# A change to a kernel

A Trainium2 kernel in raw Bass. Each change is traced through the code before it is run; then its result is given, and at the end why.

## The inputs

From the reference program:

~~~python
kernel_name = 'mk_early_fusion_d1_tok_img512_r4_20bc75'
~~~

The reference program's inputs, by name, type and shape:

~~~text
x: float32 [128, 3, 224, 224]
txt: float32 [128, 77, 128]
L0_tok_W: float32 [128, 2352]
L0_tok_b: float32 [128]
L0_tok_class_token: float32 [1, 128]
L0_tok_pos_embed: float32 [65, 128]
L0_attn_Wq: float32 [128, 128]
L0_attn_Wk: float32 [128, 128]
L0_attn_Wv: float32 [128, 128]
L0_attn_Wr: float32 [128, 128]
L0_attn_alpha: float32 [128]
L0_attn_beta: float32 [128]
L0_ffn_Wq: float32 [1024, 128]
L0_ffn_bq: float32 [1024]
L0_ffn_keys: float32 [8, 2, 128, 64]
L0_ffn_w_down_embed: float32 [16384, 128]
L0_ffn_w_up_embed: float32 [16384, 128]
~~~

## The kernel

This version passes the check below. Parts that the changes do not touch are left out, as marked.

~~~python
from contextlib import ExitStack
import concourse.bass as bass
from concourse import mybir
F32 = mybir.dt.float32
U32 = mybir.dt.uint32
ALU = mybir.AluOpType
ACT = mybir.ActivationFunctionType
AX = mybir.AxisListType
P = 128
D = 128
GRID, PATCH, CH = 8, 28, 3
IMG = GRID * PATCH
# ... lines 13 to 15 left out
N_POS = N_IMG_TOK + N_TXT
# ... lines 17 to 28 left out
BANK = 512
HEADS, TOPK, EXP = 8, 8, 128
PAIRS = [(0, 1, 8), (1, 1, 4), (2, 2, 2), (4, 4, 1)]
N_CAND = sum(ni * nj for _, ni, nj in PAIRS)
ROW = 2 * D
GELU_C = 0.7978845608028654
GELU_K = 0.044715
def group_size(g):
    return N_POS - GRP * g if isinstance(g, int) and g == N_GRP - 1 else GRP
def run_skewed(eng, count, stages):
    deepest = max(lag for lag, _ in stages)
    def step(s, parity_of_step, pair):
        for lag, fn in stages:
            if isinstance(s, int):
                if 0 <= s - lag < count:
                    fn(s - lag, (s - lag) % BUFS, (s - lag) // BUFS)
            else:
                parity = (parity_of_step - lag) % BUFS
                fn(s - lag, parity, pair - (lag + parity - parity_of_step) // BUFS)
    first = -(-deepest // BUFS) * BUFS
    last = first + (count - 1 - first) // BUFS * BUFS
    for s in range(first):
        step(s, None, None)
    with eng.Fori(first // BUFS, last // BUFS) as pair:
# ... lines 53 to 58 left out
def wait_at_gate(eng, sem, value, gate):
    eng.wait_ge(sem, value)
    eng.sem_inc(gate, 1)
def new_semaphores(nc, ctx, prefix, names):
    return [ctx.enter_context(nc.semaphore(f"{prefix}_{n}")) for n in names.split()]
# ... lines 64 to 69 left out
def build_embed(nc, m, x, txt, tok_wT, tok_b, cls, pos, attn_w, alpha, beta, wqT, bq, keysT):
    with ExitStack() as ctx:
# ... lines 72 to 90 left out
        acc = m.ps[:, 0:2, :]
        tp = m.ps[0:KC, 2:2 + 2 * T_RING, :]
# ... lines 93 to 109 left out
        def _(act):
# ... lines 111 to 118 left out
            for half in range(2):
                act.dma_start(m.keys[64 * half:64 * half + 64, :, EXP * half:EXP * half + EXP],
                              keysT[64 * half:64 * half + 64]).then_inc(weights_in, 16)
            act.sem_inc(act_copied, T_RING)
# ... lines 123 to 131 left out
        def _(pool):
# ... lines 133 to 138 left out
            pool.iota(m.count[:, :], pattern=[[1, EXP]], base=0, channel_multiplier=0,
                      allow_small_or_imprecise_dtypes=True)
        @block.tensor
        def _(pe):
            pe.sem_inc(transposed, X_CREDIT)
            pe.sem_inc(chunk_done, T_RING)
# ... lines 145 to 175 left out
        def _(dve):
            dve.sem_inc(sorted_, X_RING)
            dve.sem_inc(dve_copied, T_RING)
            dve.sem_inc(acc_read, 1)
            dve.wait_ge(const_in, 16 * (N_CONST + 2))
            dve.tensor_tensor(m.h[:, 0, :], clsb, posb[:, 0, :], ALU.mult).then_inc(cls_made, 1)
            with dve.Fori(0, GRID) as gy:
# ... lines 183 to 193 left out
                for b in range(2):
                    at = gy * GRID + (1 + HALF * b)
                    last = dve.tensor_tensor(m.h[:, bass.ds(at, HALF), :], blocks_of(acc[:, b, :], HALF),
                                             posb[:, bass.ds(at, HALF), :], ALU.mult)
                last.then_inc(acc_read, 1)
def reciprocal_deviations(nc, dve, act, m, step, root_done, variances_ready):
# ... lines 200 to 205 left out
    dve.tensor_scalar(t[:, :], var, EPS, None, ALU.add).then_inc(step, 1)
# ... lines 207 to 209 left out
    dve.tensor_tensor(t[:, :], t[:, :], m.rstd[:, :], ALU.mult).then_inc(step, 1)
    dve.wait_ge(step, variances_ready + 3)
    dve.tensor_tensor(t[:, :], t[:, :], m.rstd[:, :], ALU.mult).then_inc(step, 1)
    dve.wait_ge(step, variances_ready + 4)
    dve.tensor_scalar(t[:, :], t[:, :], -0.5, 1.5, ALU.mult, ALU.add).then_inc(step, 1)
    dve.wait_ge(step, variances_ready + 5)
    dve.tensor_tensor(m.rstd[:, :], m.rstd[:, :], t[:, :], ALU.mult).then_inc(step, 1)
    dve.wait_ge(step, variances_ready + 6)
def group_statistics(dve, m, at, n, step, before, gate):
    dve.sem_inc(gate, 1)
    for j in range(n):
        last = dve.bn_stats(m.bn6[:, j, :], m.h[:, at + j, :])
# ... lines 222 to 224 left out
        last = dve.bn_aggr(m.bn2[:, j, :], m.bn6[:, j, :])
# ... lines 226 to 228 left out
def build_statistics(nc, m):
    with ExitStack() as ctx:
# ... lines 231 to 233 left out
        def _(dve):
            dve.tensor_scalar(m.alphab[:, :], m.alphab[:, :], SCALE, None, ALU.mult)
            dve.tensor_scalar(m.betab[:, :], m.betab[:, :], SCALE, None, ALU.mult)
# ... lines 237 to 260 left out
def softmax_stages(nc, m, b, sems, r_bank, total):
# ... lines 262 to 271 left out
    def divide(pool):
        def fn(g, p, pair):
# ... lines 274 to 276 left out
            pool.tensor_tensor(w, w, bcast_last(b.rec[p][:, 0:n], D), ALU.mult).then_inc(divided, 1)
        return fn
    def sum_up(pe):
        def fn(g, p, pair):
            n = group_size(g)
            pe.wait_ge(divided, g + 1)
            pe.matmul(total[:, 0:n * D], m.ident[:, :], b.w[p][:, 0:n * D], start=isinstance(g, int) and g == 0,
                      stop=isinstance(g, int) and g == N_GRP - 1, skip_group_check=True).then_inc(summed, 1)
        return fn
    return exps, divide, sum_up
def build_query(nc, m):
    b = Softmax(m)
    with ExitStack() as ctx:
# ... lines 290 to 293 left out
        turn = [m.ps[:, p, :] for p in range(BUFS)]
        q = [m.ps[:, 2 + p, :] for p in range(BUFS)]
        total = m.ps[:, 4, :]
# ... lines 297 to 299 left out
        def _(pool):
            def norm(g, p, pair):
# ... lines 302 to 307 left out
                pool.tensor_tensor(x, x, m.rstd[:, bass.ds(at, n)].unsqueeze(2).to_broadcast([P, n, D]),
                                   ALU.mult).then_inc(normed, 1)
            run_skewed(pool, N_GRP, [(0, norm), (2, divide(pool))])
        @block.sync
        def _(sp):
            for p in range(BUFS):
                sp.sem_inc(saved[p], 16)
# ... lines 315 to 322 left out
        def _(act):
            act.sem_inc(copied, BUFS)
            act.sem_inc(exped, BUFS)
# ... lines 326 to 333 left out
        def _(pe):
            pe.sem_inc(turned, BUFS)
            pe.sem_inc(projected, BUFS)
            pe.sem_inc(summed, BUFS)
# ... lines 338 to 352 left out
        def _(dve):
            dve.sem_inc(logits, BUFS)
            dve.sem_inc(weighed, BUFS)
            def logit(g, p, pair):
# ... lines 357 to 360 left out
                dve.tensor_tensor(s, blocks_of(q[p][:, 0:n * D], n), bcast_mid(m.alphab[:, :], n), ALU.mult).then_inc(step, 1)
                dve.wait_ge(step, g + 1)
                dve.tensor_reduce(b.neg_max[p][:, 0:n], s, AX.X, ALU.max, negate=True).then_inc(logits, 1)
            def weigh(g, p, pair):
# ... lines 365 to 370 left out
                dve.tensor_tensor(hg, hg, q_g, ALU.add)
                dve.tensor_tensor(b.w[p][:, 0:n * D], b.e[p][:, 0:n * D], q[p][:, 0:n * D], ALU.mult).then_inc(weighed, 1)
            run_skewed(dve, N_GRP, [(0, logit), (1, weigh)])
            dve.wait_ge(summed, N_GRP + BUFS)
            dve.tensor_reduce(m.gq[:, :], total.rearrange("p (n d) -> p d n", d=D), AX.X, ALU.add).then_inc(done, 1)
def build_key(nc, m):
    b = Softmax(m)
    with ExitStack() as ctx:
# ... lines 379 to 381 left out
        k = [m.ps[:, p, :] for p in range(BUFS)]
        total = m.ps[:, 2, :]
# ... lines 384 to 393 left out
        def _(pe):
            pe.sem_inc(k_ready, BUFS)
            pe.sem_inc(summed, BUFS)
# ... lines 397 to 405 left out
        def _(act):
            act.sem_inc(exped, BUFS)
# ... lines 408 to 412 left out
        def _(dve):
            dve.sem_inc(r_ready, BUFS)
            dve.sem_inc(logits, BUFS)
            dve.sem_inc(weighed, BUFS)
            def logit(g, p, pair):
# ... lines 418 to 422 left out
                dve.tensor_tensor(r, blocks_of(k[p][:, 0:n * D], n), bcast_mid(m.gq[:, :], n), ALU.mult).then_inc(r_ready, 1)
                dve.wait_ge(r_ready, g + 1 + BUFS)
                dve.tensor_tensor(s, r, bcast_mid(m.betab[:, :], n), ALU.mult).then_inc(step, 1)
                dve.wait_ge(step, g + 1)
                dve.tensor_reduce(b.neg_max[p][:, 0:n], s, AX.X, ALU.max, negate=True).then_inc(logits, 1)
            def weigh(g, p, pair):
# ... lines 429 to 432 left out
                dve.tensor_tensor(b.w[p][:, 0:n * D], b.e[p][:, 0:n * D], b.r[p][:, 0:n * D], ALU.mult).then_inc(weighed, 1)
            run_skewed(dve, N_GRP, [(0, logit), (1, weigh)])
            dve.wait_ge(summed, N_GRP + BUFS)
            dve.tensor_reduce(m.gk[:, :], total.rearrange("p (n d) -> p d n", d=D), AX.X, ALU.add).then_inc(done, 1)
def build_value(nc, m, hmid):
    with ExitStack() as ctx:
        (stored, gate, gk_turned, gk_copied, v_ready, kv_ready, o_ready, step, added, root_done) = new_semaphores(
            nc, ctx, "v", "stored gate gk_turned gk_copied v_ready kv_ready o_ready step added root_done")
        v = [m.ps[:, p, :] for p in range(BUFS)]
        out = [m.ps[:, 2 + p, :] for p in range(BUFS)]
        gk_ps = m.ps[:, 4, 0:P]
# ... lines 444 to 455 left out
        def _(pe):
            pe.sem_inc(v_ready, BUFS)
            pe.sem_inc(o_ready, BUFS)
# ... lines 459 to 473 left out
        def _(dve):
            dve.sem_inc(kv_ready, BUFS)
            dve.sem_inc(added, BUFS)
# ... lines 477 to 479 left out
            def times_key(g, p, pair):
# ... lines 481 to 483 left out
                dve.tensor_tensor(blocks_of(kv[p][:, 0:n * D], n), blocks_of(v[p][:, 0:n * D], n),
                                  bcast_mid(gkT, n), ALU.mult).then_inc(kv_ready, 1)
            def add(g, p, pair):
# ... lines 487 to 489 left out
                dve.tensor_tensor(hg, hg, blocks_of(out[p][:, 0:n * D], n), ALU.add).then_inc(added, 1)
                dve.wait_ge(added, g + 1 + BUFS)
                group_statistics(dve, m, g * GRP, n, step, g * 3, gate)
            run_skewed(dve, N_GRP, [(0, times_key), (2, add)])
# ... lines 494 to 497 left out
GATHERED = 3
ROUND_POS = GATHERED + 1
ROUNDS = N_POS // ROUND_POS
TAIL_POS = N_POS - ROUNDS * ROUND_POS
STEPS = GATHERED * HEADS
PREP = dict(norm=0, top_a=2, top_b=3, pairs=4, index=5)
DENSE_PREP = dict(norm=3, top_a=5, top_b=6, pairs=7)
HALF_HEADS = HEADS // 2
CHUNK_BLOCKS = 8
BANK_BLOCKS = BANK // P
CHUNK_RING = 4
TABLE_CHUNKS = EXP // CHUNK_BLOCKS
ROUND_CHUNKS = 2 * TABLE_CHUNKS
S_BANKS = EXP // BANK_BLOCKS
HOT = 4
ITEMS = P // (2 * HOT)
DOWN_AT = {0: 3, 1: 3, 2: 3, 3: 3, 4: 2, 5: 2}
ITEMS_AT = {**dict.fromkeys(range(6, 12), 2), **dict.fromkeys(range(12, 16), 1)}
UP_AT = dict.fromkeys(range(16, 24), 2)
FIRST_ITEM_STEP = min(ITEMS_AT)
def share(table, at):
    before = sum(n for s, n in table.items() if s < at)
    return list(range(before, before + table.get(at, 0)))
assert sum(DOWN_AT.values()) == sum(UP_AT.values()) == TABLE_CHUNKS and sum(ITEMS_AT.values()) == ITEMS
class Window:
    def __init__(self, r, buf, dense=True, first=False, last=False):
        self.r, self.buf, self.dense, self.first = r, buf, dense, first
        self.tile = r * GATHERED + buf
        self.pos = r * ROUND_POS + buf
        self.next_buf = (buf + 1) % GATHERED
        self.next_round = r + 1 if buf == GATHERED - 1 else r
        self.next_pos = self.next_round * ROUND_POS + self.next_buf
        self.prep = r * ROUND_POS + (2 + buf)
# ... lines 531 to 536 stand in the diff
    with eng.Fori(1, ROUNDS - 1) as r:
        for buf in range(GATHERED):
            run(Window(r, buf))
    for buf in range(GATHERED):
        run(Window(ROUNDS - 1, buf, last=True))
    for buf in range(TAIL_POS):
        run(Window(ROUNDS, buf, dense=False))
def build_experts(nc, m, table, down_t, up_t, hmid, out):
    with ExitStack() as ctx:
        (xn_made, x_turned, x_copied, q_made, q_biased, scored, keys_step, picked, weight_in,
         weights_exped, found) = new_semaphores(
            nc, ctx, "p", "xn_made x_turned x_copied q_made q_biased scored keys_step picked weight_in "
            "weights_exped found")
        (dots, gelu_in, tanhed, valued, diag_made, rows_used, gathering, sum_read, dve_gate) = new_semaphores(
            nc, ctx, "g", "dots gelu_in tanhed valued diag_made rows_used gathering sum_read dve_gate")
        rows_in = [ctx.enter_context(nc.semaphore(f"g_rows_in{h}")) for h in range(HEADS)]
        (split_step, split_made, split_turned, coef_made, hot_made, hot_scaled, g_made, v_done, s_made,
         s_taken, up_used, dense_read) = new_semaphores(
            nc, ctx, "d", "split_step split_made split_turned coef_made hot_made hot_scaled g_made v_done s_made "
            "s_taken up_used dense_read")
        chunk_in = [ctx.enter_context(nc.semaphore(f"d_chunk_in{i}")) for i in range(CHUNK_RING)]
        h_in = [ctx.enter_context(nc.semaphore(f"h_in{b}")) for b in range(GATHERED)]
        h_stored = [ctx.enter_context(nc.semaphore(f"h_stored{b}")) for b in range(GATHERED)]
        dense_in, dense_res_in, dense_stored = new_semaphores(nc, ctx, "h", "dense_in dense_res_in dense_stored")
        n_rows, n_v, n_ring = HEADS * TOPK * ROW, EXP * P, CHUNK_RING * CHUNK_BLOCKS * P
        assert n_rows + n_v + n_ring <= BIG
        rows = m.big[:, 0:n_rows].rearrange("p (s r) -> p s r", r=ROW)
        v = m.big[:, n_rows:n_rows + n_v].rearrange("p (b t) -> p b t", t=P)
        ring = m.big[:, n_rows + n_v:n_rows + n_v + n_ring].rearrange(
            "p (c b k) -> p c b k", c=CHUNK_RING, b=CHUNK_BLOCKS)
        o = 0
# ... lines 568 to 573 left out
        xn = [take(D) for _ in range(GATHERED + 1)]
# ... lines 575 to 577 left out
        best = take(2 * HEADS * TOPK)
        best_no = take(2 * HEADS * TOPK, U32)
        cand = take(HEADS * N_CAND)
        cand_expert = take(HEADS * N_CAND)
        top = take(HEADS * TOPK)
        top_no = take(HEADS * TOPK, U32)
        hit = take(HEADS * TOPK * N_CAND)
        expert = take(HEADS * TOPK)
        experts = [take(HEADS * TOPK, U32) for _ in range(GATHERED + 1)]
        wexp = take(HEADS * TOPK)
        wsum = take(HEADS)
        weight = [take(HEADS * TOPK) for _ in range(GATHERED + 1)]
        h_buf = [take(D) for _ in range(GATHERED)]
        dot = take(HEADS * TOPK)
        square = take(TOPK)
        gin = take(2 * TOPK)
        th = take(2 * TOPK)
        half_xw = take(2 * TOPK)
        value = take(2 * TOPK)
        diag = take(2 * TOPK * P)
        dense_h = take(D)
        dense_res = take(D)
        e1_no = take(HEADS * TOPK, U32)
        e2_no = take(HEADS * TOPK, U32)
        split = take(3 * P).rearrange("p (c n k) -> p c n k", c=3, n=2)
        coef = take(3 * P // 2).rearrange("p (c t) -> p c t", c=3)
        hot1 = [take(HOT * EXP) for _ in range(2)]
        hot2 = [take(HOT * EXP) for _ in range(2)]
        hot2w = [take(HOT * EXP) for _ in range(2)]
        x_ps = m.ps[:, 0, 0:P]
        split_ps = m.ps[:, 0, P:4 * P].rearrange("p (c t) -> p c t", c=3)
        q_ps = m.ps[:, 1, :].rearrange("p (h i) -> p h i", i=P)
        s_ps = m.ps[:, 2:4, :].rearrange("p b (h e) -> p (b h) e", e=EXP)
# ... lines 611 to 617 stand in the diff
        def _(sp):
            def stream(r):
                for c in range(ROUND_CHUNKS):
                    src = down_t if c < TABLE_CHUNKS else up_t
                    at = c % TABLE_CHUNKS * CHUNK_BLOCKS * P
                    old = c - CHUNK_RING
                    if 0 <= old < TABLE_CHUNKS:
                        sp.wait_ge(s_made, r * S_BANKS + (old + 1) * (CHUNK_BLOCKS // BANK_BLOCKS))
                    else:
                        old = c if old < 0 else old - TABLE_CHUNKS + CHUNK_RING
                        sp.wait_ge(up_used, r * TABLE_CHUNKS + (old + 1))
                    sp.dma_start(ring[:, c % CHUNK_RING].rearrange("p b k -> p (b k)"),
                                 src[:, at:at + CHUNK_BLOCKS * P]).then_inc(chunk_in[c % CHUNK_RING], 16)
            with sp.Fori(0, ROUNDS) as r:
                stream(r)
        @block.gpsimd
        def _(pool):
            def gather(w):
                wait_at_gate(pool, found, w.tile + 1, gathering)
                for head in range(HEADS):
                    wait_at_gate(pool, rows_used, w.tile * HEADS + (head + 1), gathering)
                    for k in range(head * TOPK, (head + 1) * TOPK):
                        pool.indirect_dma_start(out=rows[:, k, :], out_offset=None, in_=table,
                                                in_offset=bass.IndirectOffsetOnAxis(
                                                    ap=experts[w.buf][:, k:k + 1], axis=0)).then_inc(rows_in[head], 16)
            windows(pool, gather)
        @block.scalar
        def _(act):
            def copy_turned(q, to):
                act.wait_ge(x_turned, q + 1)
                nc.scalar.activation(to, x_ps, ACT.Copy).then_inc(x_copied, 1)
            def bias_queries(q, half):
                act.wait_ge(q_made, q * 2 + (half + 1))
                act.wait_ge(scored, q * 2 + (half + 1))
                for i in range(HALF_HEADS):
                    head = half * HALF_HEADS + i
                    last = nc.scalar.activation(qT[:, head * P:(head + 1) * P], q_ps[:, i, :], ACT.Identity,
                                                bias=m.bq[:, head:head + 1])
                last.then_inc(q_biased, 1)
            def exp_weights(q):
                act.wait_ge(weight_in, q + 1)
                nc.scalar.activation(wexp, wexp, ACT.Exp).then_inc(weights_exped, 1)
            def load(b, pos):
                act.dma_start(h_buf[b], hmid[:, pos, :]).then_inc(h_in[b], 16)
            def store_and_load(w, head):
# ... lines 663 to 678 stand in the diff
                if w.buf == 1 and head == 4 and w.dense and not (isinstance(w.r, int) and w.r == ROUNDS - 1):
                    act.wait_ge(xn_made, w.prep)
                    act.dma_start(dense_h, hmid[:, w.pos + (ROUND_POS + GATHERED - 1), :]).then_inc(dense_in, 16)
            def take_scores(w, c):
                for b in range(c * CHUNK_BLOCKS // BANK_BLOCKS, (c + 1) * CHUNK_BLOCKS // BANK_BLOCKS):
                    act.wait_ge(s_made, w.r * S_BANKS + (b + 1))
                    nc.scalar.activation(v[:, b * BANK_BLOCKS:(b + 1) * BANK_BLOCKS, :], work_ps[b % 2][:, :, :],
                                         ACT.Gelu_apprx_tanh).then_inc(s_taken, 1)
            def scale_hot(w, c):
                act.wait_ge(hot_made, w.r * ITEMS + (c + 1))
                for i in range(HOT):
                    t = c * HOT + i
# ... lines 691 to 703 stand in the diff
                                                scale=value[:, i:i + 1])
                last.then_inc(diag_made, 1)
            def run(w):
                for head in range(HEADS):
                    at = w.buf * HEADS + head
                    if w.prep is not None and head == PREP["norm"]:
                        copy_turned(w.prep, xT)
                    if w.dense_prep is not None and head == DENSE_PREP["norm"]:
                        copy_turned(w.dense_prep, dense_xT)
                    down, items = (share(DOWN_AT, at), share(ITEMS_AT, at)) if w.dense else ([], [])
                    for c in down[:1]:
                        take_scores(w, c)
                    if items and items[0] == 0:
                        scale_hot(w, 0)
# ... lines 718 to 724 stand in the diff
                        if c + 1 < ITEMS:
                            scale_hot(w, c + 1)
                    for prep, when in ((w.prep, PREP), (w.dense_prep, DENSE_PREP)):
                        if prep is None:
                            continue
                        if head == when["norm"]:
                            bias_queries(prep, 0)
                        if head == when["norm"] + 1:
                            bias_queries(prep, 1)
                        if head == when["pairs"]:
                            exp_weights(prep)
                    store_and_load(w, head)
            act.sem_inc(diag_made, DIAG_CREDIT)
            act.sem_inc(s_taken, S_CREDIT)
            for b in range(GATHERED):
                load(b, b)
            act.dma_start(dense_h, hmid[:, GATHERED, :]).then_inc(dense_in, 16)
            for q, to in enumerate((xT, dense_xT)):
                copy_turned(q, to)
                bias_queries(q, 0)
# ... lines 745 to 751 stand in the diff
            act.wait_ge(dense_stored, 16 * ROUNDS)
        @block.tensor
        def _(pe):
            pe.sem_inc(scored, 2)
            pe.sem_inc(rows_used, ROWS_CREDIT)
            pe.sem_inc(up_used, CHUNK_RING)
            def turn(q, b):
                pe.wait_ge(xn_made, q + 1)
                pe.transpose(x_ps, xn[b], m.ident[:, :]).then_inc(x_turned, 1)
            def query(q, half, xT_of):
                pe.wait_ge(x_copied, q + 1)
                pe.wait_ge(q_biased, q * 2 + half) if not (isinstance(q, int) and q * 2 + half == 0) else None
                for i in range(HALF_HEADS):
                    head = half * HALF_HEADS + i
                    last = pe.matmul(q_ps[:, i, :], m.wqT[:, head * P:(head + 1) * P], xT_of, start=True, stop=True)
                last.then_inc(q_made, 1)
            def score(q, half):
                pe.wait_ge(q_biased, q * 2 + (half + 1))
                pe.wait_ge(picked, q * 2 + (half + 1))
                for i in range(HALF_HEADS):
                    head = half * HALF_HEADS + i
                    last = pe.matmul(s_ps[:, 2 * i:2 * i + 2, :], qT[:, head * P:(head + 1) * P],
                                     m.keys[:, head, :], start=True, stop=True)
                last.then_inc(scored, 1)
            def dense_down(w, c):
                pe.wait_ge(chunk_in[c % CHUNK_RING], w.r * (16 * ROUND_CHUNKS // CHUNK_RING) + 16 * (c // CHUNK_RING + 1))
                for b in range(CHUNK_BLOCKS):
                    bank, col = divmod(c * CHUNK_BLOCKS + b, BANK_BLOCKS)
                    if col == 0:
                        pe.wait_ge(s_taken, w.r * S_BANKS + (bank + 1))
                    last = pe.matmul(work_ps[bank % 2][:, col, :], ring[:, c % CHUNK_RING, b, :], dense_xT, start=True, stop=True)
                    if col == BANK_BLOCKS - 1:
# ... lines 784 to 801 stand in the diff
                for b in range(CHUNK_BLOCKS):
                    block_no = c * CHUNK_BLOCKS + b
# ... lines 804 to 813 stand in the diff
                                     start=(head == 0 and k == 0), stop=(head == HEADS - 1 and k == TOPK - 1),
                                     skip_group_check=True)
                last.then_inc(rows_used, 1)
            def run(w):
                for head in range(HEADS):
                    at = w.buf * HEADS + head
                    preps = [(q, when, b, xt) for q, when, b, xt in (
                        (w.prep, PREP, w.next_buf, xT), (w.dense_prep, DENSE_PREP, GATHERED, dense_xT)) if q is not None]
                    for q, when, b, xt in preps:
                        if head == when["norm"]:
                            turn(q, b)
                        if head == when["norm"] + 1:
                            score(q, 0)
                            query(q, 1, xt)
                    if w.dense:
                        if at == 1:
                            pe.wait_ge(split_made, w.r + 1)
                            for i in range(3):
                                last = pe.transpose(split_ps[:, i, :], split[:, i].rearrange("p n k -> p (n k)"), m.ident[:, :])
                            last.then_inc(split_turned, 1)
                        for c in share(DOWN_AT, at):
                            dense_down(w, c)
                        for c in share(ITEMS_AT, at)[:1]:
# ... lines 837 to 843 stand in the diff
                    for q, when, b, xt in preps:
                        if head == when["norm"]:
                            query(q, 0, xt)
                        if head == when["top_a"]:
                            score(q, 1)
            for q, b, xt in ((0, 0, xT), (1, GATHERED, dense_xT)):
                turn(q, b)
                query(q, 0, xt)
                score(q, 0)
# ... lines 853 to 864 stand in the diff
            def best_keys(q, half):
                wait_at_gate(dve, scored, q * 2 + (half + 3), dve_gate)
                at = half * HALF_HEADS * 2
                for i in range(2 * HALF_HEADS):
                    last = dve.max(best[:, (at + i) * TOPK:(at + i + 1) * TOPK], s_ps[:, i, :])
                last.then_inc(keys_step, 1)
                wait_at_gate(dve, keys_step, q * KEYS_STEPS + (half + 1), dve_gate)
                for i in range(2 * HALF_HEADS):
                    j = slice((at + i) * TOPK, (at + i + 1) * TOPK)
                    last = dve.max_index(best_no[:, j], best[:, j], s_ps[:, i, :])
                last.then_inc(picked, 1)
            def best_pairs(q):
                dve.wait_ge(picked, q * 2 + 3)
                sc = best.rearrange("p (h c r) -> p h c r", c=2, r=TOPK)
                no = best_no.rearrange("p (h c r) -> p h c r", c=2, r=TOPK)
                sums = cand.rearrange("p (h c) -> p h c", c=N_CAND)
                numbers = cand_expert.rearrange("p (h c) -> p h c", c=N_CAND)
                at = 0
                for i0, ni, nj in PAIRS:
                    for i in range(i0, i0 + ni) if nj > 1 else [i0]:
                        w = nj if nj > 1 else ni
                        shape = [P, HEADS, w]
                        rank = slice(i, i + 1) if nj > 1 else slice(i0, i0 + ni)
                        dve.tensor_tensor(sums[:, :, at:at + w], sc[:, :, 0, rank].to_broadcast(shape),
                                          sc[:, :, 1, 0:nj].to_broadcast(shape), ALU.add)
                        last = dve.scalar_tensor_tensor(
                            out=numbers[:, :, at:at + w], in0=no[:, :, 0, rank].to_broadcast(shape), scalar=float(EXP),
                            in1=no[:, :, 1, 0:nj].to_broadcast(shape), op0=ALU.mult, op1=ALU.add)
                        at += w
                last.then_inc(keys_step, 1)
# ... lines 895 to 905 left out
            def expert_numbers(q, b, signal):
# ... lines 907 to 912 left out
                dve.tensor_tensor(by_head, by_head,
                                  cand_expert.rearrange("p (h c) -> p h c", c=N_CAND).unsqueeze(2)
                                  .to_broadcast([P, HEADS, TOPK, N_CAND]), ALU.mult).then_inc(keys_step, 1)
                dve.wait_ge(keys_step, q * KEYS_STEPS + 6)
                dve.tensor_reduce(expert, hits, AX.X, ALU.add).then_inc(keys_step, 1)
                dve.wait_ge(keys_step, q * KEYS_STEPS + 7)
                dve.tensor_copy(experts[b], expert).then_inc(signal, 1)
                dve.wait_ge(weights_exped, q + 1)
                w = wexp.rearrange("p (h r) -> p h r", r=TOPK)
                dve.tensor_reduce(wsum, w, AX.X, ALU.add).then_inc(keys_step, 1)
                dve.wait_ge(keys_step, q * KEYS_STEPS + 8)
                dve.reciprocal(wsum, wsum).then_inc(keys_step, 1)
                dve.wait_ge(keys_step, q * KEYS_STEPS + 9)
                return dve.tensor_tensor(weight[b].rearrange("p (h r) -> p h r", r=TOPK), w, bcast_last(wsum, TOPK), ALU.mult)
            def split_pairs(w):
                expert_numbers(w.dense_q, GATHERED, split_step).then_inc(split_step, 1)
                dve.wait_ge(split_step, w.r * 3 + 2)
                number = experts[GATHERED]
                dve.tensor_scalar(e1_no, number, EXP.bit_length() - 1, None, ALU.logical_shift_right)
                dve.tensor_scalar(e2_no, number, EXP - 1, None, ALU.bitwise_and).then_inc(split_step, 1)
                dve.wait_ge(split_step, w.r * 3 + 3)
                dve.tensor_copy(split[:, 0], bcast_mid(e1_no, 2))
                dve.tensor_copy(split[:, 1], bcast_mid(e2_no, 2))
                dve.tensor_copy(split[:, 2], bcast_mid(weight[GATHERED], 2)).then_inc(split_made, 1)
            def take_coef(w):
                dve.wait_ge(split_turned, w.r + 1)
                for side in range(2):
                    part = slice(P // 2 * side, P // 2 * (side + 1))
                    last = dve.tensor_copy(coef[part], split_ps[part, :, P // 2 * side:P // 2 * (side + 1)])
                last.then_inc(coef_made, 1)
            def make_hot(w, c):
                if c == 0:
                    dve.wait_ge(coef_made, w.r + 1)
                for hot, row in ((hot1, 0), (hot2, 1)):
                    last = dve.tensor_tensor(blocks_of(hot[c % 2], HOT), bcast_mid(m.count[:, :], HOT),
# ... lines 948 to 961 stand in the diff
                weigh_values(w, c)
            def down(w, head):
                x = dot[:, head * TOPK:(head + 1) * TOPK]
                pair = slice((head % 2) * TOPK, (head % 2 + 1) * TOPK)
                dve.wait_ge(rows_in[head], w.tile * (16 * TOPK) + 16 * TOPK)
                for k in range(TOPK):
                    row = rows[:, head * TOPK + k, 0:D]
                    last = dve.tensor_tensor_reduce(row, row, xn[w.buf], 1.0, 0.0, ALU.mult, ALU.add, x[:, k:k + 1])
                last.then_inc(dots, 1)
                dve.wait_ge(dots, w.tile * (2 * HEADS) + (2 * head + 1))
                dve.tensor_tensor(square, x, x, ALU.mult).then_inc(dots, 1)
                dve.scalar_tensor_tensor(out=half_xw[:, pair], in0=x, scalar=0.5,
                                         in1=weight[w.buf][:, head * TOPK:(head + 1) * TOPK], op0=ALU.mult, op1=ALU.mult)
# ... lines 975 to 986 stand in the diff
                    items = share(ITEMS_AT, at) if w.dense else []
                    if w.prep is not None and head == PREP["norm"]:
                        dve.wait_ge(h_in[w.next_buf], w.next_round * 16 + 16)
                        normalise(h_buf[w.next_buf], w.next_pos, w.next_buf)
                    if w.dense_prep is not None and head == DENSE_PREP["norm"]:
                        dve.wait_ge(dense_in, w.r * 16 + 32)
                        normalise(dense_h, w.r * ROUND_POS + (ROUND_POS + GATHERED), GATHERED)
# ... lines 994 to 999 stand in the diff
                    if w.dense and at == 2:
                        take_coef(w)
                    if w.prep is not None:
                        if head == PREP["top_a"]:
                            best_keys(w.prep, 0)
                        if head == PREP["top_b"]:
                            best_keys(w.prep, 1)
                        if head == PREP["pairs"]:
                            best_pairs(w.prep)
                        if head == PREP["index"]:
                            expert_numbers(w.prep, w.next_buf, found)
                    if w.dense_prep is not None:
                        if head == DENSE_PREP["top_a"]:
                            best_keys(w.dense_prep, 0)
                        if head == DENSE_PREP["top_b"]:
                            best_keys(w.dense_prep, 1)
                        if head == DENSE_PREP["pairs"]:
# ... lines 1017 to 1031 stand in the diff
            best_keys(0, 1)
            best_pairs(0)
            expert_numbers(0, 0, found)
            dve.wait_ge(dense_in, 16)
            normalise(dense_h, GATHERED, GATHERED)
            best_keys(1, 0)
# ... lines 1038 to 1043 stand in the diff
          down_t, up_t, out):
    hmid = nc.dram_tensor("hmid", (P, N_POS, D), F32, kind="Internal").ap()
    m = Core()
    with ExitStack() as ctx:
        def sb(name, shape):
            return ctx.enter_context(nc.sbuf_tensor(name, shape, F32))
        m.big = sb("big", [P, BIG])
        m.scratch = sb("scratch", [P, SCRATCH])
        m.h = m.big[:, 0:N_POS * D].rearrange("p (n d) -> p n d", d=D)
        m.work = m.big[:, N_POS * D:2 * N_POS * D]
        top = SCRATCH
        def keep(n):
            nonlocal top
            top -= n
            return m.scratch[:, top:top + n]
        m.attn_w = keep(4 * D).rearrange("p (n d) -> p n d", d=D)
        m.alphab, m.betab, m.gq, m.gk = (keep(D) for _ in range(4))
        m.newton = keep(N_POS)
        m.bn6 = keep(GRP * 6).rearrange("p (n k) -> p n k", k=6)
        m.bn2 = keep(GRP * 2).rearrange("p (n k) -> p n k", k=2)
        m.small = top
        m.ident = sb("ident", [P, P])
        m.wqT = sb("wqT", [P, HEADS * P])
        m.bq = sb("bq", [P, HEADS])
        m.keys = sb("keys", [P, HEADS, 2 * EXP])
        m.count = sb("count", [P, EXP])
        m.stat = sb("stat", [P, N_POS, 2])
        m.rstd = sb("rstd", [P, N_POS])
        m.ps = ctx.enter_context(nc.psum_tensor("ps", [P, 8, BANK], F32))
        build_embed(nc, m, x, txt, tok_wT, tok_b, cls, pos, [wq, wk, wv, wr], alpha, beta, ffn_wqT, ffn_bq, keysT)
        build_statistics(nc, m)
# ... lines 1075 to 1078 left out
def kernel(**inputs):
# ... lines 1080 to 1084 left out
    data = {
# ... lines 1086 to 1092 left out
        "keysT": a["L0_ffn_keys"].transpose(1, 3, 0, 2).reshape(P, HEADS, EXP),
        "table": np.concatenate([down, up], axis=1),
        "down_t": down.reshape(EXP, EXP, D).transpose(2, 1, 0).reshape(D, EXP * EXP),
        "up_t": up.reshape(EXP, EXP * D),
# ... lines 1097 to 1102 left out
    build(nc, *aps.values(), out)
    r = run_bass_kernel_spmd(nc, [{f"in_{k}": v for k, v in data.items()}], core_ids=[0])
    return r.results[0]["out_h"]
~~~

## The check

Each version is built for the chip and then run in the instruction-level simulator with its race detector on. The run must end, and the outputs must be finite and agree with the reference within bounds. A version can fail by a data race, a semaphore race, a deadlock, NaN or inf, wrong values, a read of memory that it has not written, or a refusal by the build. The simulator fills memory that was never written with NaN and refuses most reads of bytes that still belong to an earlier tile.

## Change 1, to the kernel above

~~~diff
--- before.py
+++ after.py
@@ -531,6 +531,13 @@
         self.dense_prep = None if last or not dense or buf < GATHERED - 1 else r * ROUND_POS + (ROUND_POS + 1)
         if not dense:
             self.prep = r * ROUND_POS + (1 + buf) if buf < TAIL_POS - 1 else None
+def earlier(w, head, lag):
+    if w.first and w.buf == 0 and head < lag:
+        return None
+    return w.tile - int(head < lag), (w.buf - int(head < lag)) % GATHERED, (head - lag) % HEADS, w.tile * HEADS + (head - lag)
+def last_step(lag):
+    tile = ROUNDS * GATHERED + TAIL_POS - 1
+    return tile, TAIL_POS - 1, HEADS - 1 - lag, tile * HEADS + HEADS - 1 - lag
 def windows(eng, run):
     for buf in range(GATHERED):
         run(Window(0, buf, first=True))
@@ -611,7 +618,7 @@
         up_ps = m.ps[:, 4, 0:D]
         dense_ps = m.ps[:, 5, 0:D]
         work_ps = [m.ps[:, 6 + b, :].rearrange("p (n k) -> p n k", k=P) for b in range(2)]
-        S_CREDIT, ROWS_CREDIT, DIAG_CREDIT = 2, HEADS, 2
+        S_CREDIT, ROWS_CREDIT, DIAG_CREDIT, V_CREDIT, SUM_CREDIT = 2, HEADS, 2, 2, 1
         KEYS_STEPS = 9
         block = ctx.enter_context(nc.Block())
         @block.sync
@@ -663,16 +670,16 @@
                 b = (w.buf - 1) % GATHERED
                 r = w.r if w.buf else w.r - 1
                 if not (w.first and w.buf == 0):
-                    if head == 1:
-                        act.wait_ge(sum_read, w.tile + 1)
+                    if head == 4:
+                        act.wait_ge(sum_read, w.tile + SUM_CREDIT)
                         act.dma_start(out[:, w.pos - 1 if w.buf else w.pos - 2, :], h_buf[b]).then_inc(h_stored[b], 16)
-                    if head == 3 and w.dense and not (isinstance(r, int) and r == ROUNDS - 1 and b >= TAIL_POS):
+                    if head == 6 and w.dense and not (isinstance(r, int) and r == ROUNDS - 1 and b >= TAIL_POS):
                         act.wait_ge(h_stored[b], r * 16 + 16)
                         load(b, (r + 1) * ROUND_POS + b)
-                if w.buf == 0 and head == 2 and not w.first:
+                if w.buf == 0 and head == 3 and not w.first:
                     act.wait_ge(dense_read, w.r + 1)
                     act.dma_start(out[:, w.pos - 1, :], dense_res).then_inc(dense_stored, 16)
-                if w.buf == 0 and head == 4 and w.dense:
+                if w.buf == 0 and head == 6 and w.dense:
                     if not w.first:
                         act.wait_ge(dense_stored, w.r * 16)
                     act.dma_start(dense_res, hmid[:, w.pos + GATHERED, :]).then_inc(dense_res_in, 16)
@@ -691,13 +698,15 @@
                     last = nc.scalar.activation(hot2w[c % 2][:, i * EXP:(i + 1) * EXP], hot2[c % 2][:, i * EXP:(i + 1) * EXP],
                                                 ACT.Copy, scale=coef[:, 2, t:t + 1])
                 last.then_inc(hot_scaled, 1)
-            def head_values(w, head):
+            def tanh(w, head):
                 k = head % 2
                 act.wait_ge(gelu_in, w.tile * HEADS + (head + 1))
                 nc.scalar.activation(th[:, k * TOPK:(k + 1) * TOPK], gin[:, k * TOPK:(k + 1) * TOPK], ACT.Tanh,
                                      scale=GELU_C * GELU_K).then_inc(tanhed, 1)
-                act.wait_ge(valued, w.tile * HEADS + (head + 1))
-                act.wait_ge(rows_used, w.tile * HEADS + (head - 1 + ROWS_CREDIT))
+            def diagonals(tile, b, head, s):
+                k = head % 2
+                act.wait_ge(valued, s + 1)
+                act.wait_ge(rows_used, s + (ROWS_CREDIT - 1))
                 for k8 in range(TOPK):
                     i = k * TOPK + k8
                     last = nc.scalar.activation(diag[:, i * P:(i + 1) * P], m.ident[:, :], ACT.Copy,
@@ -718,7 +727,9 @@
                     for c in items[:1]:
                         if c + 1 < ITEMS:
                             scale_hot(w, c + 1)
-                    head_values(w, head)
+                    tanh(w, head)
+                    if earlier(w, head, 1):
+                        diagonals(*earlier(w, head, 1))
                     for c in down[1:]:
                         take_scores(w, c)
                     for c in items[1:]:
@@ -745,7 +756,8 @@
                 bias_queries(q, 1)
                 exp_weights(q)
             windows(act, run)
-            act.wait_ge(sum_read, ROUNDS * GATHERED + TAIL_POS + 1)
+            diagonals(*last_step(0))
+            act.wait_ge(sum_read, ROUNDS * GATHERED + TAIL_POS + SUM_CREDIT)
             act.dma_start(out[:, N_POS - 1, :], h_buf[TAIL_POS - 1]).then_inc(h_stored[TAIL_POS - 1], 16)
             for b in range(GATHERED):
                 act.wait_ge(h_stored[b], 16 * (ROUNDS + (1 if b < TAIL_POS else 0)))
@@ -784,18 +796,18 @@
                         last.then_inc(s_made, 1)
             def lay_out(w, c):
                 pe.wait_ge(hot_scaled, w.r * ITEMS + (c + 1))
-                pe.wait_ge(v_done, w.r * ITEMS + (c + 1))
                 if c == 0:
                     pe.wait_ge(s_taken, w.r * S_BANKS + (S_BANKS + S_CREDIT))
-                for i in range(HOT):
-                    for side in range(2):
-                        part = slice(P // 2 * side, P // 2 * (side + 1))
+                for side in range(2):
+                    pe.wait_ge(v_done, w.r * (2 * ITEMS) + (2 * c + side + 1))
+                    part = slice(P // 2 * side, P // 2 * (side + 1))
+                    for i in range(HOT):
                         last = pe.matmul(work_ps[side][:, i, :], hot1[c % 2][part, i * EXP:(i + 1) * EXP],
                                          hot2w[c % 2][part, i * EXP:(i + 1) * EXP], start=True, stop=True)
-                last.then_inc(g_made, 1)
+                    last.then_inc(g_made, 1)
             def dense_up(w, c):
                 if c == 0:
-                    pe.wait_ge(v_done, w.r * ITEMS + (ITEMS + 1))
+                    pe.wait_ge(v_done, w.r * (2 * ITEMS) + (2 * ITEMS + V_CREDIT))
                     pe.wait_ge(dense_read, w.r + 1)
                 n = TABLE_CHUNKS + c
                 pe.wait_ge(chunk_in[n % CHUNK_RING], w.r * (16 * ROUND_CHUNKS // CHUNK_RING) + 16 * (n // CHUNK_RING + 1))
@@ -804,10 +816,10 @@
                     last = pe.matmul(dense_ps, v[:, block_no, :], ring[:, n % CHUNK_RING, b, :],
                                      start=(block_no == 0), stop=(block_no == EXP - 1), skip_group_check=True)
                 last.then_inc(up_used, 1)
-            def head_sum(w, head):
+            def head_sum(tile, b, head, s):
                 if head == 0:
-                    pe.wait_ge(sum_read, w.tile + 1)
-                pe.wait_ge(diag_made, w.tile * HEADS + (head + 1 + DIAG_CREDIT))
+                    pe.wait_ge(sum_read, tile + SUM_CREDIT)
+                pe.wait_ge(diag_made, s + (1 + DIAG_CREDIT))
                 for k in range(TOPK):
                     i = (head % 2) * TOPK + k
                     last = pe.matmul(up_ps, diag[:, i * P:(i + 1) * P], rows[:, head * TOPK + k, D:ROW],
@@ -837,7 +849,8 @@
                             lay_out(w, c)
                         for c in share(UP_AT, at):
                             dense_up(w, c)
-                    head_sum(w, head)
+                    if earlier(w, head, 2):
+                        head_sum(*earlier(w, head, 2))
                     if w.dense:
                         for c in share(ITEMS_AT, at)[1:]:
                             lay_out(w, c)
@@ -853,12 +866,14 @@
                 query(q, 1, xt)
                 score(q, 1)
             windows(pe, run)
+            head_sum(*last_step(1))
+            head_sum(*last_step(0))
         @block.vector
         def _(dve):
             dve.sem_inc(picked, 1)
-            dve.sem_inc(sum_read, 1)
+            dve.sem_inc(sum_read, SUM_CREDIT)
             dve.sem_inc(dense_read, 1)
-            dve.sem_inc(v_done, 1)
+            dve.sem_inc(v_done, V_CREDIT)
             def normalise(h, pos, b):
                 dve.tensor_scalar(xn[b], h, m.stat[:, pos, 0:1], m.rstd[:, bass.ds(pos, 1)],
                                   ALU.subtract, ALU.mult).then_inc(xn_made, 1)
@@ -948,14 +963,13 @@
                                              bcast_last(coef[:, row, c * HOT:(c + 1) * HOT], EXP), ALU.is_equal)
                 last.then_inc(hot_made, 1)
             def weigh_values(w, c):
-                dve.wait_ge(g_made, w.r * ITEMS + (c + 1))
                 if c == 0:
                     dve.wait_ge(s_taken, w.r * S_BANKS + (S_BANKS + S_CREDIT))
                 for side in range(2):
+                    dve.wait_ge(g_made, w.r * (2 * ITEMS) + (2 * c + side + 1))
                     t = P // 2 * side + c * HOT
                     values = v[:, :, t:t + HOT].rearrange("p b t -> p t b")
-                    last = dve.tensor_tensor(values, values, work_ps[side][:, 0:HOT, :], ALU.mult)
-                last.then_inc(v_done, 1)
+                    dve.tensor_tensor(values, values, work_ps[side][:, 0:HOT, :], ALU.mult).then_inc(v_done, 1)
             def item(w, c):
                 if c + 1 < ITEMS:
                     make_hot(w, c + 1)
@@ -975,12 +989,19 @@
                 dve.wait_ge(dots, w.tile * (2 * HEADS) + (2 * head + 2))
                 dve.scalar_tensor_tensor(out=gin[:, pair], in0=square, scalar=1.0 / GELU_K, in1=x,
                                          op0=ALU.add, op1=ALU.mult).then_inc(gelu_in, 1)
-            def gelu(w, head):
+            def gelu(tile, b, head, s):
                 pair = slice((head % 2) * TOPK, (head % 2 + 1) * TOPK)
-                dve.wait_ge(tanhed, w.tile * HEADS + (head + 1))
-                dve.wait_ge(diag_made, w.tile * HEADS + (head + 1))
+                dve.wait_ge(tanhed, s + 1)
+                dve.wait_ge(diag_made, s + 1)
                 dve.scalar_tensor_tensor(out=value[:, pair], in0=th[:, pair], scalar=1.0, in1=half_xw[:, pair],
                                          op0=ALU.add, op1=ALU.mult).then_inc(valued, 1)
+            def add_sum(tiles, b):
+                dve.wait_ge(rows_used, tiles * HEADS + ROWS_CREDIT)
+                dve.tensor_tensor(h_buf[b], h_buf[b], up_ps, ALU.add).then_inc(sum_read, 1)
+            def add_dense(rounds):
+                dve.wait_ge(dense_res_in, rounds * 16)
+                dve.wait_ge(up_used, rounds * TABLE_CHUNKS + CHUNK_RING)
+                dve.tensor_tensor(dense_res, dense_res, dense_ps, ALU.add).then_inc(dense_read, 1)
             def run(w):
                 for head in range(HEADS):
                     at = w.buf * HEADS + head
@@ -994,6 +1015,8 @@
                     for c in items[:1]:
                         item(w, c)
                     down(w, head)
+                    if earlier(w, head, 1):
+                        gelu(*earlier(w, head, 1))
                     if w.dense and at == 0:
                         w.dense_q = 1 if w.first else (w.r * ROUND_POS + 1)
                         split_pairs(w)
@@ -1017,15 +1040,13 @@
                             best_pairs(w.dense_prep)
                     if w.dense and at == FIRST_ITEM_STEP - 1:
                         make_hot(w, 0)
-                    gelu(w, head)
                     for c in items[1:]:
                         item(w, c)
-                dve.wait_ge(rows_used, w.tile * HEADS + (HEADS + ROWS_CREDIT))
-                dve.tensor_tensor(h_buf[w.buf], h_buf[w.buf], up_ps, ALU.add).then_inc(sum_read, 1)
-                if w.dense and w.buf == GATHERED - 1:
-                    dve.wait_ge(dense_res_in, w.r * 16 + 16)
-                    dve.wait_ge(up_used, w.r * TABLE_CHUNKS + (TABLE_CHUNKS + CHUNK_RING))
-                    dve.tensor_tensor(dense_res, dense_res, dense_ps, ALU.add).then_inc(dense_read, 1)
+                    if not (w.first and w.buf == 0):
+                        if head == 1:
+                            add_sum(w.tile, (w.buf - 1) % GATHERED)
+                        if head == 1 and w.buf == 0:
+                            add_dense(w.r)
             dve.wait_ge(h_in[0], 16)
             normalise(h_buf[0], 0, 0)
             best_keys(0, 0)
@@ -1038,6 +1059,8 @@
             best_keys(1, 1)
             best_pairs(1)
             windows(dve, run)
+            gelu(*last_step(0))
+            add_sum(ROUNDS * GATHERED + TAIL_POS, TAIL_POS - 1)
 BIG = 36864
 SCRATCH = 11600
 def build(nc, x, txt, tok_wT, tok_b, cls, pos, wq, wk, wv, wr, alpha, beta, ffn_wqT, ffn_bq, keysT, table,
~~~

### Trace

1. Hunks in order.
- `earlier`, `last_step`: helpers giving (tile, buf, head, step s) for a lagged step; s = tile·8 + head.
- `V_CREDIT` = 2, `SUM_CREDIT` = 1.
- `store_and_load`: `h_buf[b]` store head 1→4, reload 3→6; `dense_res` store 2→3, reload 4→6.
- `head_values` split into `tanh` (step s) and `diagonals` (run for s−1).
- ACT tail: `diagonals(*last_step(0))`.
- `lay_out`: side loop outermost, `v_done` wait and `g_made` increment per side (banks 6, 7); `dense_up` wait rescaled.
- `head_sum` run for s−2, two tail calls (`up_ps`, bank 4).
- DVE: `v_done` credit 2; `weigh_values` per side; `gelu` run for s−1; `add_sum`, `add_dense` moved to head 1 of the next window; tail `gelu`, `add_sum`.

2. Helpers. `earlier(w,0,1)` at tile 1: tile 0, buf 0, head 7, s = 8−1 = 7, consistent. At tile 0, `head < lag` gives None. With N_POS−1 held in `h_buf[TAIL_POS-1]`, the last tile is T−1, T = ROUNDS·3 + TAIL_POS; last step L = 8T−1. `last_step(0)` gives s = L, `last_step(1)` L−1. The loops cover gelu/diagonals to L−1 and head_sum to L−2, so the tails complete each set once. In the Fori body `if earlier(...)` tests a tuple and `w.first` is False, so the test is plain Python; `w.tile - int(...)` is a register expression less a constant.

3. GELU chain, orders. DVE step s: down(s), gelu(s−1). ACT: tanh(s), diagonals(s−1). PE: head_sum(s−2).
- `tanhed >= s+1`: tanh(s) done. `valued >= s+1`: gelu(s) done. `diag_made >= s+3` with credit 2: diagonals(s) done.
- `diag` slot s%2: diagonals(s) waits `rows_used >= s+7`; credit 8, so s−1 sums, head_sum(s−2) done, the last reader of the slot.
- `value`: gelu(s) waits `diag_made >= s+1`, diagonals(s−2) done.
- `gin` slot: down(s) follows gelu(s−2), which waited `tanhed >= s−1`, tanh(s−2) done.
- `half_xw` and `th`: does down(s) overwrite `half_xw` while gelu(s−2) reads it? gelu(s−2) is issued in step s−1; down(s) waits `dots >= 2s+1`, raised on completion of a later DVE instruction, before the write. tanh(s) waits `gelu_in >= s+1`, raised after gelu(s−2) on DVE, and ACT has by then issued diagonals(s−2) behind `valued >= s−1`, which closes `th` directly.

4. Cycle? head_sum(s−2) in PE step s needs diagonals(s−2) in ACT step s−1, needing gelu(s−2) in DVE step s−1 and head_sum(s−4) in PE step s−2. down(s) needs gather of step s, waiting `rows_used >= s+1`: head_sum(s−8), PE step s−6. All point backwards.

5. `add_sum(tiles=w.tile)` at DVE step 8t+1 waits `rows_used >= 8t+8`: 8t sums, last head_sum(8t−1), PE step 8t+1, after diagonals(8t−1) (ACT step 8t, behind gelu in DVE step 8t). What precedes head_sum in PE step 8t+1? For buf 0, `split_made` from `split_pairs` at DVE `at == 0`, earlier than `add_sum`. `dense_down` waits `s_taken`, from ACT steps 0 and 1; at step 1, `take_scores(3)` precedes tanh, and `take_scores(4,5)` follow tanh(8t+1) and diagonals(8t), which need down(8t+1) and gelu(8t), both ahead of `add_sum` on DVE. For buf 1, at = 9: `lay_out` for items[0] = 6 needs `v_done` of item 5 (DVE step 8) and `hot_scaled` of item 6 (ACT step 8, `hot_made` from item 5). For buf 2, at = 17: `dense_up` needs ring chunks gated by PE's own `up_used`. No loop closes through `add_sum`.

6. Bank 4. head_sum of tile t head 0 (PE step 8t+2, `start=True`) waits `sum_read >= t+1`: t adds, tile t−1 read. For t = 0 the credit meets it. The read waits for all eight sums of tile t−1. Final: `add_sum(T, TAIL_POS−1)` waits 8T+8, all sums; ACT waits `sum_read >= T+1`, T adds, matching T−1 in-loop adds plus the tail.

7. `h_buf[b]` timing. Window t: add at head 1, store at head 4 behind `sum_read >= t+1`, reload at head 6 behind `h_stored[b] >= 16r+16`. That buffer belongs to tile t+2, normalised in window t+1 head 0 behind `h_in[next_buf] >= next_round·16+16`. ACT step 8t+6 does not depend on DVE step 8t+8. The add on tile t's buffer follows that `h_in` wait on DVE. Counts of loads and stores are unchanged.

8. `dense_res`. Round r buf 0 (r ≥ 1): `add_dense(r)` waits `dense_res_in >= 16r` (the load of round r−1, the r-th) and `up_used >= 16r+4` (credit 4, all 16r up chunks; the last at PE at = 23 of round r−1). `dense_read` reaches r+1; ACT head 3 waits r+1, stores; head 6 waits `dense_stored >= 16r`, reloads. `dense_up(r, 0)` waits `dense_read >= r+1`, so round r−1's bank 5 is read first. The last round's add relies on window (ROUNDS, 0), which exists when TAIL_POS ≥ 1; the passing store of `dense_res` uses the same window. The terms of N_POS are left out. `dense_stored` ends at 16·ROUNDS as awaited.

9. Items, 2·ITEMS = 32 per round. `lay_out(c, side)` waits `v_done >= 32r+2c+side+1`; less credit 2 that is 32r+2(c−1)+side+1 multiplies, the last being (c−1, side). c = 0, r = 0, side 1: 2, the credit. c = 5, side 0: 11−2 = 9 multiplies, index 8 = (4, 0). `weigh_values` waits `g_made >= 32r+2c+side+1`, its own side. DVE reads bank 6 while PE writes bank 7: different banks; the Trainium skill, "PSUM — Partial Sum Buffer", names collisions only per bank and quadrant. `dense_up` waits 32r+34, all 32 multiplies.

10. Row tiles. Side 0 uses rows 0–63 into bank 6, side 1 rows 64–127 into bank 7, so no two row tiles share a bank within `lay_out`; the old interleaving had the same pairing.

11. `hot` buffers. `make_hot(c+1)` writes slot (c+1)%2, read by lay_out(c−1); weigh_values(c−1) waited `g_made` for side 1 before, and the Trainium skill, "TensorE: Matmul & The Clock Gate", states matmuls complete in program order. `scale_hot(c+1)` follows `hot_made`, inheriting that order. Next round's `dense_down` into banks 6/7 follows `dense_up`'s `v_done` wait; `take_scores` writes `v` behind `s_made`, after the up matmuls.

12. `xn`, `weight`, `experts` are still read in down and gather at unchanged steps; `weight[b]`'s producer-to-reader path is untouched. No space or operand changes.

13. Weighing. Every rescaled count agrees at first, middle and last trips, and no wait cycle appears. The riskiest new access is `add_sum` reading `up_ps` a window late, closed by `dve.wait_ge(rows_used, tiles * HEADS + ROWS_CREDIT)` and `pe.wait_ge(sum_read, tile + SUM_CREDIT)`; next is the same-engine reuse of `half_xw`, closed by the `dots` wait. The version is expected to pass.

Verdict before the run: it passes the check (chance of passing: 72 in 100).

### Result

The version passed the check.

## Why change 1 passed

A near version failed with a data race:

~~~text
PsumBankConflict: PSUM bank conflict (core 0): PE WRITE(ps) and the earlier PE WRITE(ps) both use PSUM bank 6, partitions 0-31, and nothing orders them: the earlier instruction is PE instruction #3597 and engine PE is only synchronized with PE instructions through #3587. PSUM collision: two Tensor Engine matmuls from different row tiles (stationary operands at SBUF partitions 0 and 64, tiling mode 64x128) write the same PSUM bank quadrant (partitions 0-127 and 0-127) without ordering. The PE array runs different row tiles of one tiling mode concurrently; on trn2 this is NRT error 1004 (PSUM_COLLISION) at 4 or more fp32 columns per matmul and silently wrong sums at 1-2 columns.
[cut]
~~~

From that version to this one (the hunks that bear on the fault; 4 others are left out):

~~~diff
--- before.py
+++ after.py
@@ -799,12 +799,10 @@
                 if c == 0:
                     pe.wait_ge(s_taken, w.r * S_BANKS + (S_BANKS + S_CREDIT))
-                for bank in range(2):
-                    pe.wait_ge(v_done, w.r * (2 * ITEMS) + (2 * c + bank + 1))
-                    for side in range(2):
-                        part = slice(P // 2 * side, P // 2 * (side + 1))
-                        for j in range(HOT // 2):
-                            i = HOT // 2 * bank + j
-                            last = pe.matmul(work_ps[bank][:, HOT // 2 * side + j, :], hot1[c % 2][part, i * EXP:(i + 1) * EXP],
-                                             hot2w[c % 2][part, i * EXP:(i + 1) * EXP], start=True, stop=True)
+                for side in range(2):
+                    pe.wait_ge(v_done, w.r * (2 * ITEMS) + (2 * c + side + 1))
+                    part = slice(P // 2 * side, P // 2 * (side + 1))
+                    for i in range(HOT):
+                        last = pe.matmul(work_ps[side][:, i, :], hot1[c % 2][part, i * EXP:(i + 1) * EXP],
+                                         hot2w[c % 2][part, i * EXP:(i + 1) * EXP], start=True, stop=True)
                     last.then_inc(g_made, 1)
             def dense_up(w, c):
@@ -968,10 +966,9 @@
                 if c == 0:
                     dve.wait_ge(s_taken, w.r * S_BANKS + (S_BANKS + S_CREDIT))
-                for bank in range(2):
-                    dve.wait_ge(g_made, w.r * (2 * ITEMS) + (2 * c + bank + 1))
-                    t = c * HOT + bank * (HOT // 2)
-                    values = v.rearrange("p b (s t) -> p s t b", s=2)[:, :, t:t + HOT // 2, :]
-                    dve.tensor_tensor(values, values, work_ps[bank].rearrange("p (s t) b -> p s t b", s=2),
-                                      ALU.mult).then_inc(v_done, 1)
+                for side in range(2):
+                    dve.wait_ge(g_made, w.r * (2 * ITEMS) + (2 * c + side + 1))
+                    t = P // 2 * side + c * HOT
+                    values = v[:, :, t:t + HOT].rearrange("p b t -> p t b")
+                    dve.tensor_tensor(values, values, work_ps[side][:, 0:HOT, :], ALU.mult).then_inc(v_done, 1)
             def item(w, c):
                 if c + 1 < ITEMS:
~~~

The rule is in the near version's message and in the Trainium skill, "PSUM — Partial Sum Buffer": matmuls from different row tiles of one tiling mode may not write one PSUM bank quadrant without a synchronisation between them. The two sources agree.

The near `lay_out` looped `for bank`, then `for side`, so `work_ps[bank]` took operands at partitions 0–63 and then 64–127 with no wait between. That matches "stationary operands at SBUF partitions 0 and 64" in bank 6, which is `work_ps[0]`. The message names no function, but among the printed matmuls only those of `lay_out` have operands starting at partition 64, and the `v_done` wait orders one item's use of a bank after the last, so the pair is those two sides of one item.

This version writes `work_ps[side][:, i, :]` from `hot1[c % 2][part, ...]` with `part` fixed by `side`. Within `lay_out`, bank 6 sees only rows 0–63 and bank 7 only rows 64–127, the pairing that protected the kernel before the change.

Reuse of a bank is held by `pe.wait_ge(v_done, w.r * (2 * ITEMS) + (2 * c + side + 1))`. With `V_CREDIT` 2 it passes only after the multiply of item c−1 on the same side. The late read of `up_ps` is held by `dve.wait_ge(rows_used, tiles * HEADS + ROWS_CREDIT)` and `pe.wait_ge(sum_read, tile + SUM_CREDIT)`. The chip: not run.

The trace in hindsight. The forecast was right. Step 10 decided it by tying each row tile to its own bank; step 9 closed the per-side counts (11−2 = 9 multiplies; 32r+34).

One clause of step 5 is false: at `at` = 17 `dense_up` takes chunks 2 and 3, so n = 18 and 19, and `stream` gates those loads by `s_made` (`old` = 14 and 15, below `TABLE_CHUNKS`), not by `up_used`. PE raises `s_made` too, in `dense_down` of earlier steps, so the conclusion of step 5 stands.

Step 8 rested on TAIL_POS ≥ 1 with the terms of N_POS left out. Step 2 assumed the builder accepts register arithmetic in `earlier`. Step 3 closed `half_xw` by the `dots` wait on the same engine. The pass settles these three for the simulator.

To carry over. When a loop of matmuls of one tiling mode whose operands start at partitions 0 and 64 is reordered, check that each PSUM bank quadrant receives one row tile only, or that a wait that covers the earlier matmul or an explicit drain stands between the two. When a semaphore goes from one increment per item to one per bank, recount its credit and every wait on it.
